# A change to a kernel

A Trainium2 kernel in raw Bass. Each change is traced through the code before it is run; then its result is given, and at the end why.

## The inputs

The reference program's inputs, by name, type and shape:

~~~text
x: float32 [1250, 1024]
src: int32 [20000]
dst: int32 [20000]
edge_type_8: int32 [20000]
L0_gnn_weight: float32 [8, 1024, 1024]
L0_gnn_root: float32 [1024, 1024]
L0_gnn_bias: float32 [1024]
L0_gnn_w_gate: float32 [2048, 1024]
L0_gnn_b_gate: float32 [1024]
L1_gnn_W: float32 [1024, 1024]
L1_gnn_b: float32 [1024]
~~~

## The kernel

This version passes the check below. Parts that the changes do not touch are left out, as marked.

~~~python
import concourse.bass as bass
from concourse import mybir
from contextlib import ExitStack
F32 = mybir.dt.float32
F32R = mybir.dt.float32r
F16 = mybir.dt.float16
BF16 = mybir.dt.bfloat16
I32 = mybir.dt.int32
I16 = mybir.dt.int16
ALU = mybir.AluOpType
ACT = mybir.ActivationFunctionType
AXIS_X = mybir.AxisListType.X
P = 128
N, D, R, E = 1250, 1024, 8, 20000
NT = (N + P - 1) // P
NPAD = NT * P
LAST = N - (NT - 1) * P
KT = D // P
HW = 512
# ... lines 20 to 23 left out
ETILES = 2 * NPAIR
# ... lines 25 to 28 left out
UNITS_Y = 2 * R
TILES_BODY = 2 * NT
SUBSTEPS = 2 * TILES_BODY
YROWS = R * NPAD
NCOL = NPAD // 2
HIGH_CELL = 1 << 16
EXACT = 256
AHEAD = 2
# ... lines 37 to 43 stand in the diff
    bounds = [k * NPAIR // steps for k in range(steps + 1)]
    return {start + k: range(bounds[k], bounds[k + 1]) for k in range(steps)}
COUNT_PAIRS = spread(COUNT_FROM, COUNT_TO)
RUN0_PAIRS = spread(RUN0_FROM, RUN0_TO)
RUN1_PAIRS = spread(RUN1_FROM, RUN1_TO)
class Chain:
    def __init__(self, eng, sem):
        self.eng, self.sem, self.at = eng, sem, 0
    def link(self, ins):
        ins.then_inc(self.sem, 1)
        self.at = self.at + 1
        self.eng.wait_ge(self.sem, self.at)
def gnn_resnorm_kernel(nc, x, src, dst, edge_type, w_rel, w_root, b_root, w_gate, b_gate, w_gcn, b_gcn, out):
# ... lines 57 to 60 left out
    x1_d = dram("x1", (NPAD, D))
# ... lines 62 to 67 left out
    with ctx:
# ... lines 69 to 76 left out
        def place(name, shape, dt, where, skip=0):
            return nc.alloc_sbuf_tensor_at(name, shape, dt, offset=at[where] + skip)
# ... lines 79 to 86 left out
        XHI = place("XHI", [P, KT * NPAD], F32R, "xt_hi")
        XLO = place("XLO", [P, KT * NPAD], F32R, "xt_lo")
        WHI = place("WHI", [P, 2 * KT * HW], F32R, "w_hi")
        WLO = place("WLO", [P, 2 * KT * HW], F32R, "w_lo")
        WORK = place("WORK", [P, 7 * D], F32, "work")
        SPHI = place("SPHI", [P, 2 * D], F32R, "split_hi")
        SPLO = place("SPLO", [P, 2 * D], F32R, "split_lo")
        STAGE = place("STAGE", [P, 2, HW], F32, "stage")
        ONEHOT = place("ONEHOT", [P, 2, 2, P], F32R, "onehot")
        xhi = XHI[:, :].rearrange("p (k n) -> p k n", k=KT)
        xlo = XLO[:, :].rearrange("p (k n) -> p k n", k=KT)
        GCN = 2 * KT * HW
        gcn_hi = XHI[:, 0:GCN].rearrange("p (k n) -> p k n", k=KT)
# ... lines 100 to 105 stand in the diff
        gcn_raw = place("GCNRAW", [P, GCN], F32, "xt_lo")[:, :].rearrange("p (k n) -> p k n", k=KT)
        whi = WHI[:, :].rearrange("p (b k n) -> p b k n", b=2, k=KT)
        wlo = WLO[:, :].rearrange("p (b k n) -> p b k n", b=2, k=KT)
        hhi = WHI[:, :].rearrange("p (s n) -> p s n", s=KT)
        hlo = WLO[:, :].rearrange("p (s n) -> p s n", s=KT)
        sp_hi = SPHI[:, :].rearrange("p (r e n) -> p r e n", r=2, e=2)
        sp_lo = SPLO[:, :].rearrange("p (r e n) -> p r e n", r=2, e=2)
        HST_HI = place("HST_HI", [P, D], F32R, "stage")
        HST_LO = place("HST_LO", [P, D], F32R, "xt_hi", (UT + D) * 4)
        CIN = [place("CIN0", [P, NPAD], I16, "stage"), place("CIN1", [P, NPAD], I16, "raw_w")]
        U = WORK[:, 0:NT * HW].rearrange("p (g n) -> p g n", g=NT)
        COUNT = WORK[:, 0:NT * NPAD // 2].bitcast(I16).rearrange("p (g n) -> p g n", g=NT)
        RAW2 = place("RAW2", [P, 2, HW], F32, "raw_w")
        RAW3 = place("RAW3", [P, 2, HW], F32, "early")
# ... lines 120 to 132 stand in the diff
        CHUNK = 16
        KEYHOT = place("KEYHOT", [P, 2, CHUNK, NKEY], F16, "split_hi")
        LOCHOT = place("LOCHOT", [P, 2, CHUNK, P], F16, "split_lo")
        DSTHOT = place("DSTHOT", [P, 4, NCOL], BF16, "split_hi")
        SRCHOT = place("SRCHOT", [P, 4, P], BF16, "split_hi", 4 * NCOL * 2)
        TALLY = place("TALLY", [P, 2, NCOL], I32, "split_lo")
        WORTH = place("WORTH", [P, ETILES], F32, "raw_w")
        PADREC = place("PADREC", [P, ETILES, 4], I32, "split_hi")
        MEMB = WORK[0:EPART, 0:NT * ECOL].rearrange("p (g c) -> p g c", g=NT)
# ... lines 142 to 157 left out
        IDENT = small("IDENT", [P, P], F32)
        GROUP = small("GROUP", [1, NPAIR], I32)
        DINV = small("DINV", [P, NT], F32)
# ... lines 161 to 170 left out
        STATS = small("STATS", [P, 2, 6], F32)
# ... lines 172 to 177 left out
        PG = ctx.enter_context(nc.psum_tensor("PG", [P, 4, HW], F32))
        PM = ctx.enter_context(nc.psum_tensor("PM", [P, 4, HW], F32))
        def sem(name):
            return ctx.enter_context(nc.semaphore(name))
# ... lines 182 to 185 left out
        w0_in = [sem(f"w0_in{k}") for k in range(KT)]
        w_in = [sem(f"w_in{b}") for b in range(2)]
        w_hi = sem("w_hi")
        w_split = sem("w_split")
        gemm_done = sem("gemm_done")
        evac_done = sem("evac_done")
        y_out = [sem(f"y_out{b}") for b in range(2)]
# ... lines 193 to 217 left out
        count_out = sem("count_out")
        work_clear = sem("work_clear")
        got = [sem(f"got{b}") for b in range(ROWS)]
        msg_hi = sem("msg_hi")
        msg_split = sem("msg_split")
# ... lines 223 to 225 left out
        agg_out = sem("agg_out")
        bias_in = sem("bias_in")
        bias_gate_in = sem("bias_gate_in")
# ... lines 229 to 236 stand in the diff
        u_split = sem("u_split")
        tanh_done = sem("tanh_done")
        z_done = sem("z_done")
        z_read = sem("z_read")
        x1_ready = sem("x1_ready")
        x1_turned = sem("x1_turned")
        x1_hi = sem("x1_hi")
        x1_split = sem("x1_split")
        x1_out = sem("x1_out")
        var_ready = sem("var_ready")
        rstd_ready = sem("rstd_ready")
        h_done = sem("h_done")
        h_hi = sem("h_hi")
        h_split = sem("h_split")
        h_out = sem("h_out")
        h_in = [sem(f"h_in{s}") for s in range(KT)]
        c_in = [sem(f"c_in{b}") for b in range(2)]
        c_high = sem("c_high")
        c_split = sem("c_split")
        conv_done = sem("conv_done")
        conv_read = sem("conv_read")
        res_in = [sem(f"res_in{b}") for b in range(2)]
        bias1_in = sem("bias1_in")
        out_ready = sem("out_ready")
        out_done = [sem(f"out_done{b}") for b in range(2)]
        passed_pool = sem("passed_pool")
        passed_dve = sem("passed_dve")
# ... lines 264 to 269 stand in the diff
        @block.sync
        def _(sp):
            def load_w(raw, b, weight, h):
                for c in range(2):
                    rows = weight[c * (D // 2):(c + 1) * (D // 2), h * HW:(h + 1) * HW]
                    sp.dma_start(raw[:, c * (KT // 2):(c + 1) * (KT // 2), :],
                                 rows.rearrange("(k p) n -> p k n", p=P)).then_inc(w_in[b], 16)
            def load_unit(n, b, weight, h):
                sp.wait_ge(gemm_done, (n - 1) * NT)
                load_w(wraw[:, b, :, :], b, weight, h)
# ... lines 280 to 307 left out
            root_d, gate_d = (y_d[u * NPAD:(u + 2) * NPAD, :].rearrange("(h n) c -> n h c", h=2) for u in (UNITS_Y, UNITS_Y + 2))
            def load_root(t):
                sp.dma_start(ROOT.rearrange("p (h n) -> p h n", h=2), root_d[bass.ds(t * P, P), :, :]).then_inc(u_in, 16)
            def load_u(t):
                after(sp, u_ready, t)
# ... lines 313 to 349 stand in the diff
                sp.dma_start(hhi[:, s, :].bitcast(F32), hhi_d[s * P:(s + 1) * P, :]).then_inc(h_in[s], 16)
                sp.dma_start(hlo[:, s, :].bitcast(F32), hlo_d[s * P:(s + 1) * P, :]).then_inc(h_in[s], 16)
            def load_c(d, b):
                after(sp, c_split, d - 1)
                sp.dma_start(CIN[b][:, :], count_d[:, bass.ds(d * NPAD, NPAD)]).then_inc(c_in[b], 16)
            def load_res(d, b):
                after(sp, out_ready, d - 1)
                sp.dma_start(res[b], x1_d[bass.ds(d * P, P), :]).then_inc(res_in[b], 16)
            sp.wait_ge(tanh_done, NT)
            for b in range(2):
                load_c(b, b)
            sp.wait_ge(x1_out, 16 * NT)
            sp.wait_ge(h_done, NT)
            sp.dma_start(BIAS_GCN[:, :], b_gcn.partition_broadcast(P)).then_inc(bias1_in, 16)
            for b in range(2):
                load_res(b, b)
            for i in range(1, NT // 2):
                for b in range(2):
# ... lines 368 to 370 left out
        def _(pool):
            chain = Chain(pool, pool_chain)
            link = chain.link
# ... lines 374 to 449 left out
            for b in range(2):
                pool.wait_ge(w_got[b], 16 * RING * turns_w)
                nc.gpsimd.tensor_copy(W_EDGE[:, (turns_w - 1) * 2 * RING + b * RING:(turns_w - 1) * 2 * RING + (b + 1) * RING],
# ... lines 453 to 458 stand in the diff
                pool.wait_ge(work_clear, run + 1)
                for tile in range(ETILES):
                    after(pool, msg_split, tile + run * ETILES - (ROWS - 1))
                    pool.sem_inc(passed_pool, 1)
                    pool.indirect_dma_start(
                        out=raw[tile % ROWS], out_offset=None, in_=y_d[0:(run + 1) * YROWS, :],
                        in_offset=bass.IndirectOffsetOnAxis(ap=REC[:, tile, 0:1], axis=0),
                        bounds_check=(run + 1) * YROWS - 1, oob_is_err=False).then_inc(got[tile % ROWS], 16)
# ... lines 467 to 496 stand in the diff
        @block.tensor
        def _(pe):
            def turn_x(t):
# ... lines 500 to 502 left out
                for half in range(2):
                    g = 2 * t + half
                    after(pe, x_split, g - 3)
                    for j in range(4):
                        k = 4 * half + j
                        last = pe.transpose(PM[:, g % 4, j * P:(j + 1) * P], XIN[:, t % 2, k * P:(k + 1) * P], IDENT[:, :])
# ... lines 509 to 536 left out
            def message_pair(pair, n, run):
                pair = pair + run * NPAIR
                pe.wait_ge(pair_ready, pair * 2 + 2)
                pe.wait_ge(msg_split, pair * 2 + 2)
                pe.wait_ge(pair_added, pair - 1 + AHEAD)
                for e in range(2):
                    for a, part in enumerate((sp_hi, sp_lo)):
                        last = pe.matmul(PM[:, n % 2, :], ONEHOT[:, n % 2, e, :], part[:, n % 2, e, :],
                                         start=(e == 0 and a == 0), stop=(e == 1 and a == 1))
                last.then_inc(pair_done, 1)
            def steps(start, end, pairs={}, pair_step=None):
                for s in range(start, end):
                    gemm(s // SUBSTEPS, s % SUBSTEPS // 2, s % 2)
                    for pair in pairs.get(s, ()):
                        pair_step(pair, pair)
# ... lines 552 to 568 left out
            for jt in range(TILES_BODY):
                gemm(1, jt, 0)
                gemm(1, jt, 1)
                if 1 <= jt <= ECOL // CHUNK:
                    c = jt - 1
                    pe.wait_ge(chunk_ready, c + 1)
                    for e in range(CHUNK):
                        last = pe.matmul(PM[:, 3, 0:NKEY], LOCHOT[0:EPART, c % 2, e, :], KEYHOT[0:EPART, c % 2, e, :],
                                         start=(c == 0 and e == 0), stop=(c == ECOL // CHUNK - 1 and e == CHUNK - 1))
                    last.then_inc(chunk_done, 1)
            steps(2 * SUBSTEPS, RUN0_FROM, COUNT_PAIRS, count_pair)
            pe.wait_ge(deg_max_ready, 1)
# ... lines 581 to 638 stand in the diff
            def h_parts(s):
                if s < KT:
# ... lines 641 to 646 stand in the diff
                for s in order:
                    if first and s < KT:
                        pe.wait_ge(h_in[s], 32)
                    if first and s >= KT:
                        pe.wait_ge(h_split, s + 1)
                    if s == order[-1]:
                        with pe.If(large > 0):
# ... lines 654 to 672 stand in the diff
                for half in range(2):
                    g = 2 * t + half
                    act.wait_ge(x_turned, g + 1)
                    nc.scalar.activation(xhi[:, 4 * half:4 * half + 4, t * P:(t + 1) * P],
                                         PM[:, g % 4, :].rearrange("p (k n) -> p k n", k=4), ACT.Copy).then_inc(x_hi, 1)
            def w_high(k, high, raw):
                nc.scalar.activation(high[:, k, :], raw[:, k, :], ACT.Copy).then_inc(w_hi, 1)
            def evac(i, jt):
                q = i * TILES_BODY + jt
                b = jt % 2
                act.wait_ge(gemm_done, q + 1)
                after(act, y_out[b], i * (16 * NT) + 16 * (jt // 2))
                nc.scalar.activation(STAGE[:, b, :], PG[:, jt % 4, :], ACT.Copy).then_inc(evac_done, 1)
            def store_y(i, jt):
                q = i * TILES_BODY + jt
                b = jt % 2
                act.wait_ge(evac_done, q + 1)
                act.dma_start(y_d[bass.ds(q * P, P), :], STAGE[:, b, :]).then_inc(y_out[b], 16)
# ... lines 691 to 723 left out
            act.sem_inc(cells_taken, AHEAD)
            x_high(0)
            for k in range(KT):
                if k == KT // 2:
                    x_high(1)
                act.wait_ge(w0_in[k], 16)
                w_high(k, whi[:, 0, :, :], wraw[:, 0, :, :])
            for jt in range(TILES_BODY - 1):
                evac(0, jt)
                store_y(0, jt)
                if jt + 2 < NT:
                    x_high(jt + 2)
# ... lines 736 to 762 stand in the diff
                for half, d_ap in ((0, d0), (1, d1)):
# ... lines 764 to 809 stand in the diff
                act.wait_ge(out_ready, d + 1)
                if rows == P:
                    act.dma_start(out[bass.ds(d * P, P), :], result[b]).then_inc(out_done[b], 16)
                else:
                    act.dma_start(out[d * P:N, :], result[b][0:rows, :]).then_inc(out_done[b], 16)
# ... lines 815 to 819 left out
            for b in range(2):
                act.wait_ge(out_done[b], 16 * NT // 2)
        @block.vector
        def _(dve):
# ... lines 824 to 834 left out
            def w_low(m, k, high, low, raw):
                dve.wait_ge(w_hi, m + 1)
                V.tensor_tensor(low[:, k, :], raw[:, k, :], high[:, k, :].bitcast(F32), ALU.subtract).then_inc(w_split, 1)
# ... lines 838 to 968 left out
            def msg_low(pair, n, run):
                for e in range(2):
                    V.tensor_scalar(ONEHOT[:, n % 2, e, :], IOTA[:, 0:P], REC[:, bass.ds(pair * 2 + e, 1), 2].bitcast(F32), None,
                                    ALU.is_equal).then_inc(pair_ready, 1)
                for e in range(2):
                    dve.wait_ge(msg_hi, pair * 2 + (2 * run * NPAIR + e + 1))
                    V.scalar_tensor_tensor(sp_lo[:, n % 2, e, :], raw[(2 * n + e) % ROWS], W_EDGE[:, bass.ds(pair * 2 + e, 1)],
                                           sp_hi[:, n % 2, e, :].bitcast(F32), ALU.mult, ALU.subtract).then_inc(msg_split, 1)
            def msg_add(pair, n, run):
                g = group_of(pair)
                dve.wait_ge(pair_done, pair + (run * NPAIR + 1 + AHEAD))
                acc = U[:, bass.ds(g, 1), :].rearrange("p a n -> p (a n)")
                V.tensor_tensor(acc, acc, PM[:, n % 2, :], ALU.add).then_inc(pair_added, 1)
                dve.wait_ge(pair_added, pair + (run * NPAIR + 1 + AHEAD))
            def steps(start, end, pairs={}, prepare=None, add=None):
                for s in range(start, end):
                    for pair in pairs.get(s, ()):
                        prepare(pair, pair)
                        if pair > 0:
                            add(pair - 1, pair - 1)
                        if pair == NPAIR - 1:
                            add(pair, pair)
                    if s % 2 == 0 and s % SUBSTEPS > 0:
                        w_low_next(s // SUBSTEPS, s % SUBSTEPS // 2 - 1)
# ... lines 993 to 1005 left out
            for jt in range(TILES_BODY):
                w_low_next(1, jt)
                if jt < ECOL // CHUNK:
# ... lines 1009 to 1022 stand in the diff
            link(V.tensor_reduce(DEG_MAX[0:1, :], PM[0:1, 3, 0:P], AXIS_X, ALU.max))
            V.tensor_scalar(LARGE[:, :], DEG_MAX[0:1, :], float(EXACT), None, ALU.is_gt).then_inc(large_ready, 1)
# ... lines 1025 to 1083 stand in the diff
                V.scalar_tensor_tensor(low[:, 0:HW], PG[:, 2, :], sc, high[:, 0:HW].bitcast(F32), ALU.mult, ALU.subtract)
# ... lines 1085 to 1131 stand in the diff
                    last = V.scalar_tensor_tensor(y[:, h * HW:(h + 1) * HW], PG[:, 2 * b + h, :], DINV[:, bass.ds(d, 1)],
                                                  BIAS_GCN[:, h * HW:(h + 1) * HW], ALU.mult, ALU.add)
                last.then_inc(conv_read, 1)
                dve.wait_ge(conv_read, d + 1)
# ... lines 1136 to 1144 stand in the diff
            def two_tiles(i):
                counts_split(2 * i + 2, 0)
                finish(2 * i + 1, 1)
# ... lines 1148 to 1173 left out
~~~

## The check

Each version is built for the chip and then run in the instruction-level simulator with its race detector on. The run must end, and the outputs must be finite and agree with the reference within bounds. A version can fail by a data race, a semaphore race, a deadlock, NaN or inf, wrong values, a read of memory that it has not written, or a refusal by the build. The simulator fills memory that was never written with NaN and refuses most reads of bytes that still belong to an earlier tile. The race detector takes semaphore waits and drains, with what follows from them, as order. Queue order serves between TensorE's matmuls and transposes, except in the row-tile case below; on another engine it does not order a compute instruction's write after an earlier compute instruction's read, whatever the distance. It also counts as data races, when nothing orders them, two engines on one PSUM bank and 32-partition quadrant, reads included; two matmuls from different row tiles of one tiling mode into one bank and quadrant; and two Pool instructions in which different Q7 cores both read or both write the same 16 partitions, the cores being counted from each operand's start partition. A wait on an engine's compute instruction covers its earlier compute instructions. Most reads of SBUF or PSUM bytes last written under another tensor's name are refused, padding included.

## Change 1, to the kernel above

~~~diff
--- before.py
+++ after.py
@@ -37,7 +37,8 @@
 SETUP_STEP = 128
 COUNT_FROM, COUNT_TO = 133, 213
 RUN0_FROM, RUN0_TO = 226, 311
-RUN1_FROM, RUN1_TO = 325, 400
+RUN1_FROM, RUN1_TO = 325, 396
+TURN_STEP = 398
 STEPS_ALL = SUBSTEPS * (UNITS_Y + 4) // 2
 def spread(start, end):
     steps = end - start
@@ -100,6 +101,7 @@
         gcn_lo = XLO[:, 0:GCN].rearrange("p (k n) -> p k n", k=KT)
         UT = GCN
         ut_hi, ut_lo = XHI[:, UT:UT + D], XLO[:, UT:UT + D]
+        sp0_hi, sp0_lo = SPHI[:, 0:D], SPLO[:, 0:D]
         BIAS_GATE = place("BIAS_GATE", [P, D], F32, "xt_lo", (UT + D) * 4)
         BIAS_GCN = place("BIAS_GCN", [P, D], F32, "xt_hi", 4 * NPAD * 4)
         wraw = place("WRAW", [P, 2 * KT * HW], F32, "w_lo")[:, :].rearrange("p (b k n) -> p b k n", b=2, k=KT)
@@ -120,13 +122,14 @@
         raw = [WORK[:, 5 * D + r * HW:5 * D + (r + 1) * HW] for r in range(4)] + [RAW2[:, 0, :], RAW2[:, 1, :], RAW3[:, 0, :], RAW3[:, 1, :]]
         ROWS = len(raw)
         XIN = WORK[:, 5 * D:7 * D].rearrange("p (r n) -> p r n", r=2)
-        BIAS_ROOT, ROOT = WORK[:, 5 * D:6 * D], WORK[:, 6 * D:7 * D]
+        ROOT = WORK[:, 6 * D:7 * D]
         USUM = place("USUM", [P, D], F32, "raw_w")[:, :]
         SUMS = place("SUMS", [P, HW], F32, "onehot")[:, :]
         XROWS = place("XROWS", [P, D], F32, "records")[:, :]
-        TANH = place("TANH", [P, D], F32, "early")[:, :]
+        TANH_MAIN = place("TANH", [P, D], F32, "early")[:, :]
+        TANH_SECOND = place("TANH1", [P, D], F32, "stage")[:, :]
         GATE = place("GATE", [P, D], F32, "split_hi", 4 * D)[:, :]
-        X1 = place("X1", [P, D], F32, "split_lo", 4 * D)[:, :]
+        X1 = [place("X1", [P, D], F32, "split_lo", 4 * D)[:, :], WORK[:, 5 * D:6 * D]]
         HLAST = place("HLAST", [P, 2, D], F32R, "work")
         res = [WORK[:, (2 + b) * D:(3 + b) * D] for b in range(2)]
         result = [WORK[:, (5 + b) * D:(6 + b) * D] for b in range(2)]
@@ -229,8 +232,10 @@
         sums0_in = sem("sums0_in")
         u_in = sem("u_in")
         z_in = sem("z_in")
-        root_ready = sem("root_ready")
-        gate_ready = sem("gate_ready")
+        gcn_in = [sem(f"gcn_in{c}") for c in range(4)]
+        gcn_high_done = sem("gcn_high_done")
+        gcn_split = sem("gcn_split")
+        mixed = sem("mixed")
         u_ready = sem("u_ready")
         u_turned = sem("u_turned")
         u_hi = sem("u_hi")
@@ -264,6 +269,18 @@
         dve_chain = sem("dve_chain")
         pool_chain = sem("pool_chain")
         block = ctx.enter_context(nc.Block())
+        def tanh_of(t):
+            return TANH_SECOND if t == 1 else TANH_MAIN
+        def u_parts(t):
+            return (ut_hi, ut_lo) if t == 1 else (sp0_hi, sp0_lo)
+        def x1_parts(t):
+            return (sp0_hi, sp0_lo) if t == NT - 2 else (ut_hi, ut_lo)
+        def z_bank(t):
+            return 2 if t == 1 else 0
+        def counts_of(d, b):
+            if d == 0:
+                return SPHI[:, 0:NPAD], SPLO[:, 0:NPAD]
+            return XHI[:, b * NPAD:(b + 1) * NPAD], XLO[:, b * NPAD:(b + 1) * NPAD]
         def after(eng, s, value):
             if not (isinstance(value, int) and value <= 0):
                 eng.wait_ge(s, value)
@@ -313,37 +330,34 @@
                 sp.dma_start(SUMS, agg_d[bass.ds(t * P, P), :]).then_inc(u_in, 16)
                 load_root(t)
             def load_z(t):
-                after(sp, x1_ready, t)
+                after(sp, mixed, t)
                 sp.dma_start(GATE.rearrange("p (h n) -> p h n", h=2), gate_d[bass.ds(t * P, P), :, :]).then_inc(z_in, 16)
-                if isinstance(t, int) and t == NT - 1:
-                    sp.dma_start(XROWS[0:LAST, :], x[t * P:N, :]).then_inc(z_in, 16)
-                else:
-                    sp.dma_start(XROWS, x[bass.ds(t * P, P), :]).then_inc(z_in, 16)
+                rows = min(P, N - t * P)
+                sp.dma_start(XROWS[0:rows, :], x[t * P:t * P + rows, :]).then_inc(z_in, 16)
             for b in range(2):
                 sp.wait_ge(y_out[b], 16 * (UNITS_Y + 2) * NT // 2)
             sp.wait_ge(agg_out, 16)
-            sp.wait_ge(msg_split, 2 * ETILES - (ROWS - 2))
-            sp.dma_start(BIAS_ROOT, b_root.partition_broadcast(P)).then_inc(bias_in, 16)
             sp.wait_ge(msg_split, 2 * ETILES - (ROWS - 4))
             load_root(0)
             sp.wait_ge(msg_split, 2 * ETILES - (ROWS - 6))
             sp.dma_start(USUM[:, 0:HW], agg_d[0:P, :]).then_inc(sums0_in, 16)
-            load_unit(UNITS_Y + 5, 1, w_gate[0:D], 1)
             load_u(1)
             sp.wait_ge(gemm_done, (UNITS_Y + 4) * NT)
+            for k in range(KT):
+                sp.dma_start(wraw[:, 1, k, :], w_gate[k * P:(k + 1) * P, HW:D]).then_inc(w0_in[k], 16)
+            load_u(2)
             sp.dma_start(BIAS_GATE[:, :], b_gate.partition_broadcast(P)).then_inc(bias_gate_in, 16)
             for b in range(2):
                 sp.wait_ge(y_out[b], 16 * (UNITS_Y + 4) * NT // 2)
             load_z(0)
-            load_w(gcn_raw[:, :, 0:HW], 0, w_gcn, 0)
-            sp.wait_ge(w_split, (UNITS_Y + 6) * KT)
-            load_w(gcn_raw[:, :, HW:D], 1, w_gcn, 1)
-            load_u(2)
-            for i in range(0, NT - 3):
-                load_z(i + 1)
-                load_u(i + 3)
-            load_z(NT - 2)
-            load_z(NT - 1)
+            load_u(3)
+            load_z(1)
+            load_u(4)
+            load_z(2)
+            for t in range(3, NT):
+                load_z(t)
+                if t + 2 < NT:
+                    load_u(t + 2)
             sp.wait_ge(z_done, NT)
             for s in range(KT):
                 sp.wait_ge(h_out, 32 * (s + 1))
@@ -453,6 +467,10 @@
                                       WGOT[:, b, :]).then_inc(w_ready, 1)
             pool.wait_ge(cells_added, NPAIR + AHEAD)
             pool.dma_start(count_d, COUNT.rearrange("p g n -> p (g n)")).then_inc(count_out, 16)
+            def bias_into_sums(run):
+                pool.dma_start(U[:, 0, :], b_root[run * HW:(run + 1) * HW].partition_broadcast(P)).then_inc(bias_in, 16)
+            pool.wait_ge(count_out, 16)
+            bias_into_sums(0)
             for run in range(2):
                 for b in range(2):
                     pool.wait_ge(y_out[b], 16 * R * NT // 2 * (run + 1))
@@ -467,30 +485,31 @@
                 if run == 0:
                     pool.wait_ge(pair_added, NPAIR + AHEAD)
                     pool.dma_start(agg_d[0:NPAD, :].rearrange("(g p) n -> p g n", p=P), U).then_inc(agg_out, 16)
-            pool.wait_ge(bias_in, 16)
-            def add_root(t):
-                pool.wait_ge(u_in, t * 32 + 16)
-                nc.gpsimd.tensor_tensor(ROOT, ROOT, BIAS_ROOT, ALU.add).then_inc(root_ready, 1)
-            def add_gate(t):
-                pool.wait_ge(z_in, t * 32 + 32)
-                nc.gpsimd.tensor_tensor(GATE, GATE, BIAS_GATE[:, :], ALU.add).then_inc(gate_ready, 1)
+                    pool.wait_ge(agg_out, 16)
+                    bias_into_sums(1)
+            pool.wait_ge(gemm_done, (UNITS_Y + 4) * NT)
+            pool.wait_ge(w0_in[KT - 1], 32)
+            for h in range(2):
+                for c in range(2):
+                    rows = w_gcn[c * (D // 2):(c + 1) * (D // 2), h * HW:(h + 1) * HW]
+                    pool.dma_start(gcn_raw[:, c * (KT // 2):(c + 1) * (KT // 2), h * HW:(h + 1) * HW],
+                                   rows.rearrange("(k p) n -> p k n", p=P)).then_inc(gcn_in[2 * h + c], 16)
+            def gcn_low(h, k):
+                pool.wait_ge(gcn_high_done, h * KT + k + 1)
+                cols = slice(h * HW, (h + 1) * HW)
+                nc.gpsimd.tensor_tensor(gcn_lo[:, k, cols], gcn_raw[:, k, cols], gcn_hi[:, k, cols].bitcast(F32),
+                                        ALU.subtract).then_inc(gcn_split, 1)
             def rstd(t):
                 pool.wait_ge(var_ready, t + 1)
                 nc.gpsimd.tensor_tensor(RSTD[:, :], VAR[:, :], MINUS_HALF[:, 0:1], ALU.pow).then_inc(rstd_ready, 1)
-            add_root(0)
-            add_root(1)
-            pool.wait_ge(bias_gate_in, 16)
-            add_gate(0)
+            for k in range(KT // 2):
+                gcn_low(0, k)
             rstd(0)
-            add_root(2)
-            for i in range(0, NT - 3):
-                add_gate(i + 1)
-                rstd(i + 1)
-                add_root(i + 3)
-            for t in (NT - 2, NT - 1):
-                add_gate(t)
-                rstd(t)
-            for t in range(NT, 2 * NT):
+            for k in range(KT // 2, KT):
+                gcn_low(0, k)
+            for k in range(KT):
+                gcn_low(1, k)
+            for t in range(1, 2 * NT):
                 rstd(t)
             pool.wait_ge(count_out, 16)
             pool.wait_ge(agg_out, 16)
@@ -581,58 +600,69 @@
             pe.wait_ge(cells_taken, NPAIR + AHEAD)
             pe.transpose(PM[:, 3, 0:P], DEG_MAX[:, 0:1].to_broadcast([P, P]), IDENT[:, :]).then_inc(deg_max_turned, 1)
             steps(RUN0_FROM, RUN1_FROM, RUN0_PAIRS, lambda pair, n: message_pair(pair, n, 0))
-            steps(RUN1_FROM, STEPS_ALL, RUN1_PAIRS, lambda pair, n: message_pair(pair, n, 1))
+            steps(RUN1_FROM, TURN_STEP, RUN1_PAIRS, lambda pair, n: message_pair(pair, n, 1))
             def turn_u(t):
                 pe.wait_ge(u_ready, t + 1)
                 after(pe, u_split, t)
                 for k in range(KT):
                     last = pe.transpose(PM[:, k // 4, (k % 4) * P:(k % 4 + 1) * P], USUM[:, k * P:(k + 1) * P], IDENT[:, :])
                 last.then_inc(u_turned, 1)
-            def gate(t):
+            def gate(t, h):
+                bank = z_bank(t) + h
                 pe.wait_ge(u_split, t + 1)
-                after(pe, z_read, t)
-                for h in range(2):
-                    for k in range(KT):
-                        if h == 1 and isinstance(t, int) and t == 0:
-                            pe.wait_ge(w_split, (UNITS_Y + 5) * KT + k + 1)
-                        for n, (lhs, rhs) in enumerate(((ut_hi, whi), (ut_hi, wlo), (ut_lo, whi))):
-                            last = pe.matmul(PG[:, h, :], lhs[:, k * P:(k + 1) * P], rhs[:, h, k, :],
-                                             start=(k == 0 and n == 0), stop=(k == KT - 1 and n == 2))
-                last.then_inc(z_done, 1)
+                if t < 2:
+                    pe.wait_ge(evac_done, (UNITS_Y + 3) * NT + 6 + bank + 1)
+                after(pe, z_read, t if t > 2 else t - 1)
+                high, low = u_parts(t)
+                for k in range(KT):
+                    if t == 0:
+                        pe.wait_ge(w_split, (UNITS_Y + 4 + h) * KT + k + 1)
+                    for n, (lhs, rhs) in enumerate(((high, whi), (high, wlo), (low, whi))):
+                        last = pe.matmul(PG[:, bank, :], lhs[:, k * P:(k + 1) * P], rhs[:, h, k, :],
+                                         start=(k == 0 and n == 0), stop=(k == KT - 1 and n == 2))
+                if h == 1:
+                    last.then_inc(z_done, 1)
             def turn_x1(t):
                 pe.wait_ge(x1_ready, t + 1)
                 after(pe, x1_split, t)
                 for k in range(KT):
-                    last = pe.transpose(PM[:, 2 + k // 4, (k % 4) * P:(k % 4 + 1) * P], X1[:, k * P:(k + 1) * P], IDENT[:, :])
+                    last = pe.transpose(PM[:, 2 + k // 4, (k % 4) * P:(k % 4 + 1) * P], X1[t % 2][:, k * P:(k + 1) * P], IDENT[:, :])
                 last.then_inc(x1_turned, 1)
             def conv_in(t):
                 pe.wait_ge(x1_split, t + 1)
                 after(pe, h_split, t)
+                if t == 0:
+                    pe.wait_ge(z_read, 2)
+                high, low = x1_parts(t)
                 for h in range(2):
                     for k in range(KT):
-                        if isinstance(t, int) and t == 0:
-                            pe.wait_ge(w_split, (UNITS_Y + 6 + h) * KT + k + 1)
-                        for n, (lhs, rhs) in enumerate(((SPHI, gcn_hi), (SPHI, gcn_lo), (SPLO, gcn_hi))):
+                        if t == 0:
+                            pe.wait_ge(gcn_split, h * KT + k + 1)
+                        for n, (lhs, rhs) in enumerate(((high, gcn_hi), (high, gcn_lo), (low, gcn_hi))):
                             last = pe.matmul(PG[:, 2 + h, :], lhs[:, k * P:(k + 1) * P], rhs[:, k, h * HW:(h + 1) * HW],
                                              start=(k == 0 and n == 0), stop=(k == KT - 1 and n == 2))
                 last.then_inc(h_done, 1)
-            pe.wait_ge(w_split, (UNITS_Y + 5) * KT)
             turn_u(0)
-            gate(0)
+            steps(TURN_STEP, STEPS_ALL)
             turn_u(1)
-            gate(1)
-            turn_x1(0)
+            gate(0, 0)
+            gate(1, 0)
+            gate(0, 1)
             turn_u(2)
-            conv_in(0)
-            turn_x1(1)
-            for i in range(1, NT - 2):
-                gate(i + 1)
-                turn_u(i + 2)
+            gate(1, 1)
+            gate(2, 0)
+            for i in range(NT - 3):
+                turn_x1(i)
+                gate(i + 2, 1)
+                turn_u(i + 3)
                 conv_in(i)
-                turn_x1(i + 1)
-            gate(NT - 1)
+                gate(i + 3, 0)
+            turn_x1(NT - 3)
+            gate(NT - 1, 1)
+            turn_x1(NT - 2)
+            conv_in(NT - 3)
+            turn_x1(NT - 1)
             conv_in(NT - 2)
-            turn_x1(NT - 1)
             conv_in(NT - 1)
             pe.wait_ge(large_ready, 1)
             large = pe.value_load(LARGE[0:1, 0:1], min_val=0, max_val=1)
@@ -641,6 +671,7 @@
                     return hhi[:, s, :], hlo[:, s, :]
                 return (HLAST[:, 0, :], HLAST[:, 1, :]) if s == KT else (ut_hi, ut_lo)
             def conv(d, b, first):
+                c_hi, c_lo = counts_of(d, b)
                 pe.wait_ge(c_high, d + 1)
                 after(pe, conv_read, d - 1)
                 order = [KT] + list(range(KT)) + [KT + 1]
@@ -654,19 +685,37 @@
                             pe.wait_ge(c_split, d + 1)
                             for s_low in order:
                                 for h in range(2):
-                                    pe.matmul(PG[:, 2 * b + h, :], XLO[:, b * NPAD + s_low * P:b * NPAD + (s_low + 1) * P],
+                                    pe.matmul(PG[:, 2 * b + h, :], c_lo[:, s_low * P:(s_low + 1) * P],
                                               h_parts(s_low)[0][:, h * HW:(h + 1) * HW], start=False, stop=False)
                     for n, part in enumerate(h_parts(s)):
                         for h in range(2):
-                            last = pe.matmul(PG[:, 2 * b + h, :], XHI[:, b * NPAD + s * P:b * NPAD + (s + 1) * P],
+                            last = pe.matmul(PG[:, 2 * b + h, :], c_hi[:, s * P:(s + 1) * P],
                                              part[:, h * HW:(h + 1) * HW], start=(s == order[0] and n == 0),
                                              stop=(s == order[-1] and n == 1))
                 last.then_inc(conv_done, 1)
+            def conv_by_halves(d, b):
+                c_hi, c_lo = counts_of(d, b)
+                pe.wait_ge(c_high, d + 1)
+                after(pe, conv_read, d - 1)
+                for h in range(2):
+                    for s in range(KT + 2):
+                        for n, part in enumerate(h_parts(s)):
+                            last = pe.matmul(PG[:, 2 * b + h, :], c_hi[:, s * P:(s + 1) * P], part[:, h * HW:(h + 1) * HW],
+                                             start=(s == 0 and n == 0), stop=(s == KT + 1 and n == 1))
+                        if s == KT:
+                            with pe.If(large > 0):
+                                pe.wait_ge(c_split, d + 1)
+                                for s_low in range(KT + 2):
+                                    pe.matmul(PG[:, 2 * b + h, :], c_lo[:, s_low * P:(s_low + 1) * P],
+                                              h_parts(s_low)[0][:, h * HW:(h + 1) * HW], start=False, stop=False)
+                    last.then_inc(conv_done, 1)
             for b in range(2):
                 conv(b, b, b == 0)
             for i in range(1, NT // 2):
                 for b in range(2):
-                    conv(2 * i + b, b, False)
+                    if 2 * i + b < NT - 1:
+                        conv(2 * i + b, b, False)
+            conv_by_halves(NT - 1, 1)
         @block.scalar
         def _(act):
             def x_high(t):
@@ -736,27 +785,29 @@
                 w_high_next(0, jt)
             steps(SUBSTEPS, RUN0_FROM, COUNT_PAIRS)
             steps(RUN0_FROM, RUN1_FROM, RUN0_PAIRS, 0)
-            steps(RUN1_FROM, STEPS_ALL, RUN1_PAIRS, 1)
-            evac(UNITS_Y // 2 + 1, TILES_BODY - 1)
-            store_y(UNITS_Y // 2 + 1, TILES_BODY - 1)
+            steps(RUN1_FROM, TURN_STEP, RUN1_PAIRS, 1)
             def gate_high():
-                act.wait_ge(w_in[1], (UNITS_Y + 6) // 2 * 32)
                 for k in range(KT):
+                    act.wait_ge(w0_in[k], 32)
                     w_high(k, whi[:, 1, :, :], wraw[:, 1, :, :])
             def gcn_high(h):
                 cols = slice(h * HW, (h + 1) * HW)
-                act.wait_ge(w_in[h], (UNITS_Y + 7 + h) // 2 * 32)
                 for k in range(KT):
-                    w_high(k, gcn_hi[:, :, cols], gcn_raw[:, :, cols])
+                    act.wait_ge(gcn_in[2 * h + k // (KT // 2)], 16)
+                    nc.scalar.activation(gcn_hi[:, k, cols], gcn_raw[:, k, cols], ACT.Copy).then_inc(gcn_high_done, 1)
             def u_high(t):
                 act.wait_ge(u_turned, t + 1)
-                after(act, z_done, t)
+                if t == 1:
+                    act.wait_ge(gemm_done, (UNITS_Y + 4) * NT)
+                else:
+                    after(act, z_done, t if t > 2 else t - 1)
                 for half in range(2):
-                    nc.scalar.activation(ut_hi[:, half * HW:(half + 1) * HW], PM[:, half, :], ACT.Copy).then_inc(u_hi, 1)
+                    nc.scalar.activation(u_parts(t)[0][:, half * HW:(half + 1) * HW], PM[:, half, :], ACT.Copy).then_inc(u_hi, 1)
             def tanh_u(t):
                 act.wait_ge(u_ready, t + 1)
-                after(act, x1_ready, t)
-                nc.scalar.activation(TANH, USUM, ACT.Tanh).then_inc(tanh_done, 1)
+                if t != 1:
+                    after(act, mixed, t if t > 2 else t - 1)
+                nc.scalar.activation(tanh_of(t), USUM, ACT.Tanh).then_inc(tanh_done, 1)
             def h_high(t, d0, d1):
                 act.wait_ge(h_done, t + 1)
                 act.wait_ge(dinv_ready, 1)
@@ -764,46 +815,53 @@
                     nc.scalar.activation(d_ap, PG[:, 2 + half, :], ACT.Copy, scale=DINV[:, bass.ds(t, 1)]).then_inc(h_hi, 1)
             def x1_high(t):
                 act.wait_ge(x1_turned, t + 1)
-                after(act, h_done, t)
+                if t == 0:
+                    act.wait_ge(z_done, 2)
+                elif t == NT - 2:
+                    act.wait_ge(z_done, NT)
+                else:
+                    act.wait_ge(h_done, t if t < NT - 2 else t - 1)
                 for half in range(2):
-                    nc.scalar.activation(SPHI[:, half * HW:(half + 1) * HW], PM[:, 2 + half, :], ACT.Copy).then_inc(x1_hi, 1)
-                act.dma_start(x1_d[bass.ds(t * P, P), :], X1).then_inc(x1_out, 16)
+                    nc.scalar.activation(x1_parts(t)[0][:, half * HW:(half + 1) * HW], PM[:, 2 + half, :], ACT.Copy).then_inc(x1_hi, 1)
+                act.dma_start(x1_d[bass.ds(t * P, P), :], X1[t % 2]).then_inc(x1_out, 16)
             def h_store(t):
                 act.wait_ge(h_split, t + 1)
                 act.dma_start(hhi_d[bass.ds(t * P, P), :], HST_HI[:, :].bitcast(F32)).then_inc(h_out, 16)
                 act.dma_start(hlo_d[bass.ds(t * P, P), :], HST_LO[:, :].bitcast(F32)).then_inc(h_out, 16)
+            def staged_h(t):
+                if t == 0:
+                    act.wait_ge(mixed, 2)
+                after(act, h_out, t * 32)
+                h_high(t, HST_HI[:, 0:HW], HST_HI[:, HW:D])
             u_high(0)
+            tanh_u(0)
+            steps(TURN_STEP, STEPS_ALL)
+            evac(UNITS_Y // 2 + 1, TILES_BODY - 1)
+            store_y(UNITS_Y // 2 + 1, TILES_BODY - 1)
+            u_high(1)
+            for b in range(2):
+                act.wait_ge(y_out[b], 16 * (UNITS_Y + 4) * NT // 2)
+            tanh_u(1)
             gate_high()
-            tanh_u(0)
-            u_high(1)
-            tanh_u(1)
+            u_high(2)
             gcn_high(0)
+            tanh_u(2)
             x1_high(0)
             gcn_high(1)
-            for b in range(2):
-                act.wait_ge(y_out[b], 16 * (UNITS_Y + 4) * NT // 2)
-            def tile_body(t, staged):
-                if t_in(t + 2):
-                    u_high(t + 2)
-                if staged:
-                    after(act, h_out, t * 32)
-                    h_high(t, HST_HI[:, 0:HW], HST_HI[:, HW:D])
-                else:
-                    place_h = HLAST[:, 0, :] if t == NT - 2 else ut_hi
-                    h_high(t, place_h[:, 0:HW], place_h[:, HW:D])
-                if t_in(t + 1):
-                    x1_high(t + 1)
-                if t_in(t + 2):
-                    tanh_u(t + 2)
-                if staged:
-                    h_store(t)
-            def t_in(t):
-                return not isinstance(t, int) or t < NT
-            tile_body(0, True)
-            for i in range(1, NT - 2):
-                tile_body(i, True)
-            tile_body(NT - 2, False)
-            tile_body(NT - 1, False)
+            for i in range(NT - 3):
+                if i > 0:
+                    x1_high(i)
+                u_high(i + 3)
+                tanh_u(i + 3)
+                staged_h(i)
+                h_store(i)
+            x1_high(NT - 3)
+            x1_high(NT - 2)
+            staged_h(NT - 3)
+            h_store(NT - 3)
+            x1_high(NT - 1)
+            h_high(NT - 2, HLAST[:, 0, 0:HW], HLAST[:, 0, HW:D])
+            h_high(NT - 1, ut_hi[:, 0:HW], ut_hi[:, HW:D])
             act.wait_ge(h_out, 32 * KT)
             act.wait_ge(x1_out, 16 * NT)
             def store(d, b, rows):
@@ -1009,14 +1067,17 @@
                     hot_chunk(jt)
                 if jt == ECOL // CHUNK + 2:
                     inverse_counts()
+            def start_sums(run):
+                dve.wait_ge(bias_in, run * 16 + 16)
+                V.tensor_copy(U[:, 1:NT, :], U[:, 0:1, :].to_broadcast([P, NT - 1, HW])).then_inc(work_clear, 1)
+                dve.wait_ge(work_clear, run + 1)
             steps(2 * SUBSTEPS, SETUP_STEP)
             count_setup()
             steps(SETUP_STEP, COUNT_TO, COUNT_PAIRS, count_hot, count_add)
             dve.wait_ge(count_out, 16)
             for row in raw:
                 V.memset(row, 0.0)
-            V.memset(WORK[:, 0:NT * HW], 0.0).then_inc(work_clear, 1)
-            dve.wait_ge(work_clear, 1)
+            start_sums(0)
             steps(COUNT_TO, RUN0_FROM)
             dve.wait_ge(dinv_ready, 1)
             dve.wait_ge(deg_max_turned, 1)
@@ -1025,59 +1086,58 @@
             steps(RUN0_FROM, RUN0_TO, RUN0_PAIRS, lambda pair, n: msg_low(pair, n, 0), lambda pair, n: msg_add(pair, n, 0))
             dve.wait_ge(agg_out, 16)
             V.tensor_scalar(REC[:, :, 0], REC[:, :, 0], float(YROWS), None, ALU.add)
-            V.memset(WORK[:, 0:NT * HW], 0.0).then_inc(work_clear, 1)
-            dve.wait_ge(work_clear, 2)
+            start_sums(1)
             steps(RUN0_TO, RUN1_FROM)
-            steps(RUN1_FROM, STEPS_ALL, RUN1_PAIRS, lambda pair, n: msg_low(pair, n, 1), lambda pair, n: msg_add(pair, n, 1))
+            steps(RUN1_FROM, TURN_STEP, RUN1_PAIRS, lambda pair, n: msg_low(pair, n, 1), lambda pair, n: msg_add(pair, n, 1))
             def gate_low():
                 for k in range(KT):
                     w_low((UNITS_Y + 5) * KT + k, k, whi[:, 1, :, :], wlo[:, 1, :, :], wraw[:, 1, :, :])
-            def gcn_low(h):
-                cols = slice(h * HW, (h + 1) * HW)
-                for k in range(KT):
-                    w_low((UNITS_Y + 6 + h) * KT + k, k, gcn_hi[:, :, cols], gcn_lo[:, :, cols], gcn_raw[:, :, cols])
-            def make_first_u():
-                dve.wait_ge(sums0_in, 16)
-                dve.wait_ge(root_ready, 1)
-                V.tensor_tensor(USUM[:, 0:HW], USUM[:, 0:HW], ROOT[:, 0:HW], ALU.add)
-                V.tensor_tensor(USUM[:, HW:D], U[:, 0, :], ROOT[:, HW:D], ALU.add).then_inc(u_ready, 1)
             def make_u(t):
-                dve.wait_ge(root_ready, t + 1)
+                dve.wait_ge(u_in, t * 32 + 16)
+                if t == 0:
+                    dve.wait_ge(sums0_in, 16)
                 after(dve, u_turned, t)
                 after(dve, tanh_done, t)
-                V.tensor_tensor(USUM[:, 0:HW], SUMS, ROOT[:, 0:HW], ALU.add)
-                V.tensor_tensor(USUM[:, HW:D], U[:, bass.ds(t, 1), :].rearrange("p a n -> p (a n)"), ROOT[:, HW:D],
-                                ALU.add).then_inc(u_ready, 1)
+                V.tensor_tensor(USUM[:, 0:HW], USUM[:, 0:HW] if t == 0 else SUMS, ROOT[:, 0:HW], ALU.add)
+                V.tensor_tensor(USUM[:, HW:D], U[:, t, :], ROOT[:, HW:D], ALU.add).then_inc(u_ready, 1)
             def u_low(t):
+                high, low = u_parts(t)
                 dve.wait_ge(u_hi, t * 2 + 2)
-                V.tensor_tensor(ut_lo[:, 0:HW], PM[:, 0, :], ut_hi[:, 0:HW].bitcast(F32), ALU.subtract)
-                V.tensor_tensor(ut_lo[:, HW:D], PM[:, 1, :], ut_hi[:, HW:D].bitcast(F32), ALU.subtract).then_inc(u_split, 1)
+                V.tensor_tensor(low[:, 0:HW], PM[:, 0, :], high[:, 0:HW].bitcast(F32), ALU.subtract)
+                V.tensor_tensor(low[:, HW:D], PM[:, 1, :], high[:, HW:D].bitcast(F32), ALU.subtract).then_inc(u_split, 1)
             def norm(y, ready, t):
                 for h in range(2):
                     last = V.bn_stats(STATS[:, h, :], y[:, h * HW:(h + 1) * HW])
                 link(last)
+                norm_from_stats(y, ready, t)
+            def norm_from_stats(y, ready, t):
                 dve.sem_inc(passed_dve, 1)
                 link(V.bn_aggr(MV[:, :], STATS[:, :, :].rearrange("p a b -> p (a b)")))
                 V.tensor_scalar(VAR[:, :], MV[:, 1:2], EPS, None, ALU.add).then_inc(var_ready, 1)
                 dve.wait_ge(rstd_ready, t + 1)
                 V.tensor_scalar(y, y, MV[:, 0:1], RSTD[:, 0:1], ALU.subtract, ALU.mult).then_inc(ready, 1)
+            def before_z(t):
+                tanh = tanh_of(t)
+                dve.wait_ge(tanh_done, t + 1)
+                dve.wait_ge(z_in, t * 32 + 32)
+                if t == 0:
+                    dve.wait_ge(bias_gate_in, 16)
+                V.tensor_tensor(tanh, tanh, XROWS, ALU.subtract)
+                link(V.tensor_tensor(GATE, GATE, BIAS_GATE[:, :], ALU.add))
             def make_z(t):
-                dve.wait_ge(tanh_done, t + 1)
-                dve.wait_ge(gate_ready, t + 1)
-                V.tensor_tensor(TANH, TANH, XROWS, ALU.subtract)
+                bank = z_bank(t)
                 dve.wait_ge(z_done, t + 1)
-                V.tensor_tensor(GATE[:, 0:HW], PG[:, 0, :], GATE[:, 0:HW], ALU.add)
-                V.tensor_tensor(GATE[:, HW:D], PG[:, 1, :], GATE[:, HW:D], ALU.add).then_inc(z_read, 1)
+                V.tensor_tensor(GATE[:, 0:HW], PG[:, bank, :], GATE[:, 0:HW], ALU.add)
+                V.tensor_tensor(GATE[:, HW:D], PG[:, bank + 1, :], GATE[:, HW:D], ALU.add).then_inc(z_read, 1)
             def blend(t):
+                y = X1[t % 2]
                 dve.wait_ge(z_read, t + 1)
-                after(dve, x1_turned, t)
-                after(dve, x1_out, t * 16)
-                link(V.tensor_tensor(GATE, GATE, TANH, ALU.mult))
-                link(V.scalar_tensor_tensor(X1, XROWS, 2.0, GATE, ALU.mult, ALU.add))
-                norm(X1, x1_ready, t)
-            def make_x1(t):
-                make_z(t)
-                blend(t)
+                after(dve, x1_turned, t - 1)
+                after(dve, x1_out, (t - 1) * 16)
+                link(V.tensor_tensor(GATE, GATE, tanh_of(t), ALU.mult))
+                link(V.scalar_tensor_tensor(y, XROWS, 2.0, GATE, ALU.mult, ALU.add))
+                dve.sem_inc(mixed, 1)
+                norm(y, x1_ready, t)
             def h_low(t, high, low):
                 dve.wait_ge(h_hi, t * 2 + 2)
                 sc = DINV[:, bass.ds(t, 1)]
@@ -1085,47 +1145,66 @@
                 V.scalar_tensor_tensor(low[:, HW:D], PG[:, 3, :], sc, high[:, HW:D].bitcast(F32), ALU.mult,
                                        ALU.subtract).then_inc(h_split, 1)
             def x1_low(t):
+                high, low = x1_parts(t)
                 dve.wait_ge(x1_hi, t * 2 + 2)
-                V.tensor_tensor(SPLO[:, 0:HW], PM[:, 2, :], SPHI[:, 0:HW].bitcast(F32), ALU.subtract)
-                V.tensor_tensor(SPLO[:, HW:D], PM[:, 3, :], SPHI[:, HW:D].bitcast(F32), ALU.subtract).then_inc(x1_split, 1)
-            make_first_u()
+                V.tensor_tensor(low[:, 0:HW], PM[:, 2, :], high[:, 0:HW].bitcast(F32), ALU.subtract)
+                V.tensor_tensor(low[:, HW:D], PM[:, 3, :], high[:, HW:D].bitcast(F32), ALU.subtract).then_inc(x1_split, 1)
+            make_u(0)
+            steps(TURN_STEP, STEPS_ALL)
             u_low(0)
+            make_u(1)
+            u_low(1)
             gate_low()
-            make_u(1)
+            make_u(2)
+            before_z(0)
             make_z(0)
-            u_low(1)
+            u_low(2)
             blend(0)
-            make_u(2)
-            gcn_low(0)
+            make_u(3)
+            before_z(1)
+            make_z(1)
             x1_low(0)
-            gcn_low(1)
-            for i in range(0, NT - 3):
-                u_low(i + 2)
-                make_x1(i + 1)
+            blend(1)
+            for i in range(NT - 3):
+                if i > 0:
+                    x1_low(i)
+                    before_z(i + 2)
+                    make_z(i + 2)
+                    u_low(i + 3)
+                else:
+                    u_low(i + 3)
+                    before_z(i + 2)
+                    make_z(i + 2)
+                blend(i + 2)
+                if i + 4 < NT:
+                    make_u(i + 4)
                 h_low(i, HST_HI[:, :], HST_LO[:, :])
-                x1_low(i + 1)
-                make_u(i + 3)
-            u_low(NT - 1)
-            make_x1(NT - 2)
+            x1_low(NT - 3)
+            before_z(NT - 1)
+            make_z(NT - 1)
+            x1_low(NT - 2)
+            blend(NT - 1)
             h_low(NT - 3, HST_HI[:, :], HST_LO[:, :])
-            x1_low(NT - 2)
-            make_x1(NT - 1)
-            h_low(NT - 2, HLAST[:, 0, :], HLAST[:, 1, :])
             x1_low(NT - 1)
             def counts_high(d, b):
                 dve.wait_ge(c_in[b], (d - b) * 8 + 16)
-                dve.wait_ge(h_done, NT)
+                dve.wait_ge(h_done, NT if d > 0 else NT - 1)
+                if d == 0:
+                    dve.wait_ge(x1_out, 16 * (NT - 1))
                 after(dve, conv_done, d - 1)
-                V.tensor_copy(XHI[:, b * NPAD:(b + 1) * NPAD], CIN[b][:, :]).then_inc(c_high, 1)
+                V.tensor_copy(counts_of(d, b)[0], CIN[b][:, :]).then_inc(c_high, 1)
             def counts_low(d, b):
                 dve.wait_ge(c_high, d + 1)
-                V.tensor_tensor(XLO[:, b * NPAD:(b + 1) * NPAD], CIN[b][:, :], XHI[:, b * NPAD:(b + 1) * NPAD].bitcast(F32),
-                                ALU.subtract).then_inc(c_split, 1)
+                high, low = counts_of(d, b)
+                V.tensor_tensor(low, CIN[b][:, :], high.bitcast(F32), ALU.subtract).then_inc(c_split, 1)
             def counts_split(d, b):
                 counts_high(d, b)
                 counts_low(d, b)
             def finish(d, b):
                 y = result[b]
+                if d == NT - 1:
+                    finish_halves(d, b)
+                    return
                 dve.wait_ge(conv_done, d + 1)
                 after(dve, out_done[b], (d - b) * 8)
                 for h in range(2):
@@ -1136,9 +1215,23 @@
                 dve.wait_ge(res_in[b], (d - b) * 8 + 16)
                 link(V.scalar_tensor_tensor(y, y, 0.0, res[b], ALU.max, ALU.add))
                 norm(y, out_ready, d + NT)
+            def finish_halves(d, b):
+                y = result[b]
+                after(dve, out_done[b], (d - b) * 8)
+                dve.wait_ge(res_in[b], (d - b) * 8 + 16)
+                for h in range(2):
+                    half = y[:, h * HW:(h + 1) * HW]
+                    dve.wait_ge(conv_done, d + h + 1)
+                    link(V.scalar_tensor_tensor(half, PG[:, 2 * b + h, :], DINV[:, d:d + 1], BIAS_GCN[:, h * HW:(h + 1) * HW],
+                                                ALU.mult, ALU.add))
+                    link(V.scalar_tensor_tensor(half, half, 0.0, res[b][:, h * HW:(h + 1) * HW], ALU.max, ALU.add))
+                    last = V.bn_stats(STATS[:, h, :], half)
+                link(last)
+                norm_from_stats(y, out_ready, d + NT)
             counts_high(0, 0)
+            h_low(NT - 2, HLAST[:, 0, :], HLAST[:, 1, :])
+            counts_low(0, 0)
             h_low(NT - 1, ut_hi, ut_lo)
-            counts_low(0, 0)
             counts_split(1, 1)
             dve.wait_ge(bias1_in, 16)
             finish(0, 0)
~~~

### Trace

1. The hunks in order.
 - RUN1 now ends at step 396 and TURN_STEP = 398 is new.
 - sp0_hi/sp0_lo are the first halves of SPHI/SPLO. X1 becomes two buffers (split_lo second half, WORK 5D:6D). A second TANH sits in "stage".
 - root_ready and gate_ready are removed; gcn_in[4], gcn_high_done, gcn_split and mixed are added.
 - The u_parts, x1_parts, z_bank and counts_of helpers are added.
 - SP: loads are reordered and the gate weight uses w0_in.
 - Pool: the bias goes by DMA into U row 0, with gcn loads and gcn_low; add_root and add_gate are gone.
 - PE: gate is split by halves over banks 0-1 or 2-3, with a new order and conv_by_halves.
 - ACT: new order, staged_h, and x1 stores from X1[t % 2].
 - DVE: start_sums, before_z, blend with x1_out at `(t - 1) * 16`, counts_high(0) into SPHI with x1_out at `16 * (NT - 1)`, and finish_halves.
 - Numbers: NT = 10, KT = 8, HW = 512, NPAD = 1280, UNITS_Y = 16.

2. U seeding. Pool waits `count_out` 16, then sends bias into U row 0. DVE waits `bias_in` at 16, then 32, copies to rows 1..9, and increments work_clear. Run 1's DMA follows `pool.wait_ge(agg_out, 16)`, so U has been stored. Both operands are WORK. Ordered.

3. PSUM for gate. The last four evacuations are q = 196..199 in PG banks 0..3; the wait `(UNITS_Y + 3) * NT + 6 + bank + 1` gives 197+bank, which is exact. gate(2,0) waits z_read 1, after which make_z(0) has read banks 0-1. gate(3,0) waits z_read 3. conv_in(0) takes banks 2-3, and `pe.wait_ge(z_read, 2)` places it after make_z(1).

4. Split buffers. Does x1_high(0) overwrite ut while gate(1) reads it? It waits z_done 2, which gate(1,1) sets. u_high(2) into sp0 waits z_done 1, after gate(0). u_high(1) into the XHI tail waits gemm_done 200. x1_high(8) into sp0 waits z_done 10. All four have their reader finished.

5. Stage bytes. tanh_u(1) writes TANH1 after both y_out waits at 16*100. HST_HI, on the same bytes, is first written in staged_h(0) after `mixed` 2, which follows blend(1)'s linked use of TANH1.

6. Start-up deadlock. Could tanh_u(2), waiting mixed 1, block blend(0)? blend(0) increments mixed before norm, and norm's rstd(0) needs only gcn_low(0, 0..3), fed by gcn_high(0), which ACT runs before tanh_u(2). before_z(0) needs load_z(0), which follows load_u(2) (u_ready 2). make_u(3) needs tanh_done 3 and load_u(3). No cycle found.

7. x1_out in the loop. One semaphore counts all x1 stores, each 16. blend(t) now waits for stores 0..t-2 only. Can store t-1 be in flight then? For blend(2), the wait is 16 (store 0). Store 1 is issued in x1_high(1), which follows tanh_u(3) on ACT, which waits `mixed` 3. That increment stands in blend(2) behind the x1_out wait. So only store 0 can count. A middle trip, blend(5): wait 64; store 4 follows tanh_u(6), which waits mixed 6, inside blend(5). Same closure, through blend(8): store 7 follows tanh_u(9), which waits mixed 9.

8. The last blend. blend(9) waits x1_out 128, meaning stores 0..7. ACT's tail is `x1_high(NT - 3)`, `x1_high(NT - 2)`, `staged_h(NT - 3)`. No tanh_u stands between stores 7 and 8. x1_high(8) waits x1_turned 9 and z_done 10. PE's turn_x1(8) waits x1_ready 9, set in blend(8), and x1_split 8, from x1_low(7), which needs only x1_high(7)'s activations. None of these needs store 7 to have landed; blend(8) waited only 112.

9. DVE's tail is x1_low(7), before_z(9), make_z(9), x1_low(8), blend(9). x1_low(8) waits x1_hi 18, so x1_high(8)'s activations are done before blend(9), and store 8 is the next ACT instruction with no further wait. Stores 7 and 8 can therefore both be adding to x1_out while DVE waits for 128. The sixteen increments above 112 may be a mixture of both. The Trainium skill's DMA page warns that two DMAs in flight sharing one semaphore let a wait pass before the earlier has landed, and that completion is not FIFO per issuing engine. blend(9) then writes X1[1], which store 7 may still be reading.

10. The same form returns in counts_high(0,0): `dve.wait_ge(x1_out, 16 * (NT - 1))` asks for 144. DVE has just run x1_low(9), after x1_high(9)'s activations, so store 9 can be in flight. Store 8 has been awaited by nobody. Store 9's increments can meet that wait too, while the write to SPLO columns 1024..1279 in counts_low, and the reuse of split_lo, depends on store 8 having read X1[0]. A second instance.

11. h_out for comparison: staged_h(t) waits 32*t before the next pair of stores, so a later pair cannot stand in for a counted one in SP's `32 * (s + 1)` waits. No mixture there.

12. Finish. conv_by_halves increments conv_done to 10, then 11, and finish_halves waits 10 and 11. The banks are 2 and 3, so DVE's read of bank 2 meets PE only in bank 3. conv_read 8 covers finish(7). PE order at the tail: conv_in(9) needs h_split 9 from h_low(8), which follows counts_high(0,0); that needs h_done 9 and c_in[0], loaded after tanh_done 10. No cycle.

13. Weighing. Data placement, PSUM and waiting order hold in the traced lines. The fault is a shared count at the tail: blend(9)'s wait for 128, with stores 7 and 8 unordered, is met first; the 144 wait follows. The ordering lapse exists in the wait structure itself, whatever the timing, and values would most likely still come out right. A reuse of X1 as a data race would be its consequence; the ambiguous wait is the direct fault. The forecast is a semaphore race on x1_out.

Verdict before the run: it fails with a semaphore race (chance of passing: 10 in 100).

### Result

The version failed with a semaphore race.

~~~text
SemaphoreRace: DVE (I-22744) waits for semaphore $187 x1_out >= 128, which can be met by Activation (I-15488) (incremented it to 128) and also by Activation (I-15493) (incremented it to 144): on hardware the wait may pass after either.
~~~

## Trying a fix

Step 9 found it: the DVE wait `x1_out >= 128` is `blend(9)`; Activation I-15488 is store 7 (to 128) and I-15493 is store 8 (to 144). Step 10 gives the twin at 144. Holding each store behind its predecessor's count repairs both.

~~~diff
--- before.py
+++ after.py
@@ -824,4 +824,5 @@
                 for half in range(2):
                     nc.scalar.activation(x1_parts(t)[0][:, half * HW:(half + 1) * HW], PM[:, 2 + half, :], ACT.Copy).then_inc(x1_hi, 1)
+                after(act, x1_out, t * 16)
                 act.dma_start(x1_d[bass.ds(t * P, P), :], X1[t % 2]).then_inc(x1_out, 16)
             def h_store(t):
~~~

Store t now starts only after stores 0..t-1 have completed, so store 8 follows all increments counted by the wait for 128, and store 9 those counted by 144. Both X1 buffers remain, as does `(t - 1) * 16`. ACT waits only for its own earlier stores, which need nothing later, so no cycle arises and no count changes. The risk left is a second fault behind the first, likely in tail reuse or left-out lines. Chance of passing: 86 in 100.

The patched version passed the check.

The pass confirms that the added wait removes the reported race and brings no deadlock in the check; it was not run on a chip. It cures both the 128 and the 144 wait, but orders more than needed: stores from different X1 buffers no longer overlap, and ACT holds its later work until the previous store has landed. One semaphore per buffer, raised by the stores in `x1_high` and with the waits on `x1_out` recounted to match, should avoid that.

## Why change 1 failed

When a `>=` wait has to show that a DMA has landed, an increment that the wait does not count is safe only if it is ordered after the wait or after the increments counted. Store 8's increments are ordered after neither the wait for 128 nor store 7's increments, and the Trainium skill's DMA page gives the mechanism. Before the change `after(dve, x1_out, t * 16)` covered every earlier store, so at most one was in flight. On a chip `blend(9)` could overwrite `X1[1]` while store 7 still reads it, so harm is possible (not run).

The trace in hindsight. Steps 7 to 9 decided it: they found the trips closed up to `blend(8)` and the missing `tanh_u` at the tail. Step 10's second instance, the 144 wait in `counts_high(0, 0)`, is not named by the message and so not run on its own; in the patched version store 9 is issued only after ACT's own wait for 144. The pass also agrees with steps 2 to 6, 11 and 12 in the simulator: no deadlock, bank conflict or buffer overlap appeared.

To carry over. When a DMA source becomes two buffers and a reuse wait is relaxed by one trip, check on every trip, the tail included, whether a later store on the same semaphore can be issued before that wait passes, and if it can, whether it is at least ordered after the increments that the wait counts. Per-buffer semaphores keep the count unambiguous; holding each store until the earlier ones have landed does so too, at the price of their overlap.
